# A change to a kernel

A Trainium2 kernel in raw Bass. Each change is traced through the code before it is run; then its result is given, and at the end why.

## The kernel

This version passes the check below. Parts that the changes do not touch are left out, as marked.

~~~python
from contextlib import ExitStack
import concourse.bass as bass
from concourse import mybir
ALU = mybir.AluOpType
ACT = mybir.ActivationFunctionType
AX_X = mybir.AxisListType.X
F32 = mybir.dt.float32
BF16 = mybir.dt.bfloat16
I32 = mybir.dt.int32
U32 = mybir.dt.uint32
P = 128
SAMPLES = 64
# ... lines 13 to 15 left out
T = IMG + TXT
D = 256
KD = D // P
QUAD = 4
NQ = SAMPLES // QUAD
C = QUAD * T
KTOK = 768 // P
INNER = 512
J = INNER // P
NS = 16
RANK = 64
TAPS = 4
EPS = 1e-5
COL_B1, COL_B2, COL_CW, COL_CB, COL_DTB, COL_DS, COL_AL = 0, 4, 8, 24, 28, 32, 36
COLS = COL_AL + J * NS
class Memory:
    def __init__(self, nc, ctx, prefix):
        self.nc, self.ctx, self.prefix = nc, ctx, prefix
        self.semaphores = []
    def sb(self, name, shape, dt=F32):
        return self.ctx.enter_context(self.nc.sbuf_tensor(self.prefix + name, shape, dt))
    def ps(self, name, shape, dt=F32):
        return self.ctx.enter_context(self.nc.psum_tensor(self.prefix + name, shape, dt))
    def sem(self, name):
        self.semaphores.append(self.ctx.enter_context(self.nc.semaphore(self.prefix + name)))
        return self.semaphores[-1]
def layer_norm_stats(e, tile, stats, mv, veps, sem, base, spare):
    for s in range(QUAD):
        ins = e.bn_stats(stats[0:T, s, :], tile[0:T, s, :])
    ins.then_inc(sem, 1)
    e.wait_ge(sem, base + 1)
    e.memset(spare, 0.0)
    for s in range(QUAD):
        ins = e.bn_aggr(mv[0:T, s, :], stats[0:T, s, :])
    ins.then_inc(sem, 1)
    e.wait_ge(sem, base + 2)
    e.tensor_scalar(veps[0:T, :], mv[0:T, :, 1], EPS, None, ALU.add).then_inc(sem, 1)
def mixer_phase(nc, io, idf, h_out):
    with ExitStack() as ctx:
        m = Memory(nc, ctx, "m_")
        tokw = m.sb("tokw", [P, KTOK, D])
        w1 = m.sb("w1", [P, KD, INNER])
        w2 = m.sb("w2", [P, KD, INNER])
        xpw = m.sb("xpw", [P, J, 96])
        dtw = m.sb("dtw", [RANK, INNER])
        wo = m.sb("wo", [P, J, D])
        cols = m.sb("cols", [P, COLS])
        brow = m.sb("brow", [1, 2, D])
        nega = m.sb("nega", [P, J * NS])
        ones = m.sb("ones", [1, P])
        sel = m.sb("sel", [96, 2 * NS, P], BF16)
        half = m.sb("half", [P, QUAD])
        patches = m.sb("patches", [P, KTOK, QUAD * ROWS])
        fresh = m.sb("fresh", [P, QUAD, D])
        h = m.sb("h", [P, QUAD, D])
        u = [m.sb(f"u{b}", [P, J, QUAD, T]) for b in (0, 1)]
        gate = [m.sb(f"gate{b}", [P, J, QUAD, T]) for b in (0, 1)]
        delta = [m.sb(f"delta{b}", [P, J, QUAD, T]) for b in (0, 1)]
        du = [m.sb(f"du{b}", [P, J, QUAD, T]) for b in (0, 1)]
        bc = [m.sb(f"bc{b}", [96, C], BF16) for b in (0, 1)]
        stats = m.sb("stats", [P, QUAD, 6])
        mv = m.sb("mv", [P, QUAD, 2])
        spare = m.sb("spare", [1, 1])
        veps = m.sb("veps", [P, QUAD])
        rstd = m.sb("rstd", [P, QUAD])
# ... lines 81 to 95 stand in the diff
        pp = [m.ps(f"pp{b}", [P, 512]) for b in (0, 1)]
        weights = m.sem("weights")
        patch_in = m.sem("patch_in")
        text_in = m.sem("text_in")
        kept = m.sem("kept")
        back = m.sem("back")
        stored = m.sem("stored")
        consts = m.sem("consts")
        dconsts = m.sem("dconsts")
        aconsts = m.sem("aconsts")
        proj = m.sem("proj")
        a_gate = m.sem("a_gate")
        a_dt = m.sem("a_dt")
        d_tok = m.sem("d_tok")
        d_ln = m.sem("d_ln")
        g_rstd = m.sem("g_rstd")
        d_xn = m.sem("d_xn")
# ... lines 113 to 119 stand in the diff
        a_sp = m.sem("a_sp")
        d_sp = m.sem("d_sp")
        t_b = m.sem("t_b")
        t_c = m.sem("t_c")
        a_bs = m.sem("a_bs")
        a_cs = m.sem("a_cs")
        a_da = m.sem("a_da")
        g_dbu = m.sem("g_dbu")
        d_scan = m.sem("d_scan")
        d_hc = m.sem("d_hc")
        t_y = m.sem("t_y")
        d_yg = m.sem("d_yg")
# ... lines 132 to 137 stand in the diff
            if q < 1:
                return {-2: 0, -1: 3, 0: 3 + PRE}[q]
            return q * (PRE + POST) + (3 + PRE - POST) - (3 if q == NQ - 1 else 0)
        def use(q, k):
            at = q - (2 if k in (TOK, XT, XT + 1) else 1)
            if isinstance(at, int) and at == -2:
                return (TOK, XT, XT + 1).index(k)
            if isinstance(at, int) and at < 1:
                return during(at) + k
            late = isinstance(at, int) and at == NQ - 2 and k > TOK
            return during(at) + (POST + k - (1 if late else 0))
        def out_use(q, r):
            if isinstance(q, int) and q == NQ - 1:
                return during(NQ - 1) + POST + r
            return during(q + 1) + r
        block = ctx.enter_context(nc.Block())
        @block.sync
        def _(sp):
            sp.dma_start(tokw[:], io["tokw"].rearrange("(k p) n -> p k n", p=P)).then_inc(weights, 16)
            sp.dma_start(w1[:], io["w1"].rearrange("(k p) n -> p k n", p=P)).then_inc(weights, 16)
            sp.dma_start(w2[:], io["w2"].rearrange("(k p) n -> p k n", p=P)).then_inc(weights, 16)
            sp.dma_start(xpw[:], io["xpw"].rearrange("(k p) n -> p k n", p=P)).then_inc(weights, 16)
            sp.dma_start(dtw[:], io["dtw"]).then_inc(weights, 16)
            sp.dma_start(wo[:], io["wo0"].rearrange("(k p) n -> p k n", p=P)).then_inc(weights, 16)
            sp.dma_start(cols[:], io["cols"]).then_inc(weights, 16)
            sp.dma_start(brow[:], io["brow"][:, 0:2, :]).then_inc(weights, 16)
            def quad_of(tensor, q):
                return tensor[bass.ds(q * QUAD, QUAD), :, :].rearrange("s t d -> t s d")
            def load(q):
                if not first(q):
                    sp.wait_ge(proj, use(q - 1, TOK) + 1)
                sp.dma_start(patches[:], io["patches"][bass.ds(q, 1), :, :, :].rearrange("q p k n -> p (q k) n"))\
                    .then_inc(patch_in, 16)
                if not first(q):
                    sp.wait_ge(kept, 16 * q)
                    sp.wait_ge(d_xn, q)
                sp.dma_start(fresh[IMG:T, :, :], quad_of(io["txt"], q)).then_inc(text_in, 16)
            def keep(q):
                sp.wait_ge(d_tok, q + 1)
                sp.dma_start(quad_of(h_out, q), fresh[0:T, :, :]).then_inc(kept, 16)
            def fetch(q):
                if not first(q):
                    sp.wait_ge(stored, 16 * q)
                sp.wait_ge(kept, 16 * (q + 1))
                sp.dma_start(h[0:T, :, :], quad_of(h_out, q)).then_inc(back, 16)
            def store(q):
                sp.wait_ge(d_h, 2 * q + 2)
                sp.dma_start(quad_of(h_out, q), h[0:T, :, :]).then_inc(stored, 16)
            load(0)
            for q in (0, 1):
                keep(q)
                load(q + 1)
            fetch(0)
            keep(2)
            load(3)
            with sp.Fori(1, NQ - 3) as q:
                store(q - 1)
                fetch(q)
                keep(q + 2)
                load(q + 3)
            for q in range(NQ - 3, NQ):
                store(q - 1)
                fetch(q)
                if q + 2 < NQ:
                    keep(q + 2)
            store(NQ - 1)
            sp.wait_ge(stored, 16 * NQ)
        @block.gpsimd
        def _(pool):
            pool.memset(ones[:], 1.0).then_inc(consts, 1)
            pool.memset(half[:], -0.5).then_inc(consts, 1)
            pool.memset(sel[:], 0.0).then_inc(consts, 1)
            for b in (0, 1):
                pool.memset(da[b][:, :, :, 0:1], 0.0).then_inc(consts, 1)
            pool.memset(upad[:, :, :, 0:TAPS - 1], 0.0).then_inc(consts, 1)
            pool.wait_ge(consts, 6)
            for a in range(3):
                part = sel[32 * a:32 * a + 32, :, :]
                pool.affine_select(out=part, in_=part, compare_op=ALU.not_equal, fill=1.0, base=0,
                                   pattern=[[-1, 2 * NS], [0, P]], channel_multiplier=1).then_inc(consts, 1)
            def pre_a(slot, q):
                if slot == 11:
                    pool.wait_ge(d_ln, q * 3 + 3)
                    pool.tensor_tensor(rstd[0:T, :], veps[0:T, :], half[0:T, :], ALU.pow).then_inc(g_rstd, 1)
# ... lines 222 to 231 stand in the diff
                                   du[b][:].rearrange("p j s t -> p j (s t)"),
                                   bs[n % 4][:, :].unsqueeze(1).to_broadcast([P, J, C]), ALU.mult).then_inc(g_dbu, 1)
            def step(n, q, b, more):
                ahead(products, n, 1, q, b, more)
            run_quads(pool, lambda slot, q, b: None, pre_a, step, lambda: products(0, 0, 0))
        @block.scalar
        def _(act):
            act.wait_ge(weights, 128)
            act.activation(nega[:], cols[:, COL_AL:COL_AL + J * NS], ACT.Exp).then_inc(aconsts, 1)
            act.wait_ge(aconsts, 1)
            act.activation(nega[:], nega[:], ACT.Copy, scale=-1.0).then_inc(aconsts, 1)
            act.wait_ge(aconsts, 2)
            act.wait_ge(consts, 9)
            act.preload_act_table_set("natural_log_exp_and_others")
            def pre_a(slot, q):
                if slot == 15:
                    act.wait_ge(proj, use(q, XT) + KD)
                    for k in range(KD):
                        act.activation(xnt[:, k, :], pp[(XT + k) % 2][:, 0:C], ACT.Copy).then_inc(a_xnt, 1)
            def pre_b(slot, q, b):
                if slot in (5, 6):
                    for j in (2 * slot - 10, 2 * slot - 9):
                        act.wait_ge(proj, use(q, U + j) + 1)
                        if j == 0:
                            act.wait_ge(d_sp, q * 3)
                        act.activation(upad[:, j, :, TAPS - 1:], pp[(U + j) % 2][:, 0:C].rearrange("p (s t) -> p s t", s=QUAD),
                                       ACT.Identity, bias=cols[:, COL_B1 + j:COL_B1 + j + 1])\
                           .then_inc(a_upad, 1)
                        act.wait_ge(a_upad, q * J + (j + 1))
                        act.activation(u[b][:, j, :, :], upad[:, j, :, 0:T], ACT.Identity,
                                       scale=cols[:, COL_CW + j * TAPS:COL_CW + j * TAPS + 1],
                                       bias=cols[:, COL_CB + j:COL_CB + j + 1]).then_inc(a_tap, 1)
                if slot in (7, 8):
                    for j in (2 * slot - 14, 2 * slot - 13):
                        act.wait_ge(proj, use(q, G + j) + 1)
                        act.activation(gate[b][:, j, :, :].rearrange("p s t -> p (s t)"), pp[(G + j) % 2][:, 0:C],
                                       ACT.Identity, bias=cols[:, COL_B2 + j:COL_B2 + j + 1]).then_inc(a_gate, 1)
                if slot == 8:
                    act.wait_ge(d_conv, q * 3 * J + 3 * J)
                    act.activation(u[b][:], u[b][:], ACT.Sigmoid).then_inc(a_u, 1)
                    act.wait_ge(a_gate, q * J + J)
                    act.activation(gate[b][:], gate[b][:], ACT.Sigmoid)
                    act.preload_act_table_set("natural_log_exp_and_others")
                if slot in (12, 13):
                    for j in (2 * slot - 24, 2 * slot - 23):
                        act.wait_ge(proj, use(q, DT + j) + 1)
                        zin = pp[(DT + j) % 2][:, 0:C]
                        bias = cols[:, COL_DTB + j:COL_DTB + j + 1]
# ... lines 280 to 293 stand in the diff
                    act.wait_ge(g_dbu, q * NS + (n - 3))
                act.activation(bs[n % 4][:], pb[:, 0:C], ACT.Copy).then_inc(a_bs, 1)
                act.wait_ge(t_c, q * NS + (n + 1))
                if not (first(q) and n < 4):
                    act.wait_ge(d_hc, q * NS + (n - 3))
                act.activation(cs[n % 4][:], pc[:, 0:C], ACT.Copy).then_inc(a_cs, 1)
            def decays(n, q, b):
                if n == 0:
                    act.wait_ge(d_sp, q * 3 + 3)
                if not (first(q) and n < 2):
                    act.wait_ge(d_scan, q * NS + (n - 1))
                for j in range(J):
                    ins = act.activation(da[n % 2][:, j, :, 1:T], delta[b][:, j, :, 1:T], ACT.Exp,
                                         scale=nega[:, j * NS + n:j * NS + n + 1])
                ins.then_inc(a_da, 1)
            def step(n, q, b, more):
                ahead(rows, n, 2, q, b, more)
                ahead(decays, n, 1, q, b, more)
            def start():
                for n in range(2):
                    rows(n, 0, 0)
                decays(0, 0, 0)
            run_quads(act, pre_b, pre_a, step, start)
        @block.vector
        def _(dve):
            dve.wait_ge(weights, 128)
            dve.wait_ge(consts, 9)
            def pre_a(slot, q):
                if slot == 9:
                    dve.wait_ge(text_in, 16 * (q + 1))
                    dve.wait_ge(proj, use(q, TOK) + 1)
                    for r in (0, 1):
                        ins = dve.tensor_copy(fresh[0:IMG, r::2, :],
                                              pp[TOK % 2][64 * r:64 * r + IMG, :].rearrange("p (a d) -> p a d", a=2))
                    ins.then_inc(d_tok, 1)
                    dve.wait_ge(d_tok, q + 1)
                    layer_norm_stats(dve, fresh, stats, mv, veps, d_ln, q * 3, spare[:])
                if slot == 12:
                    dve.wait_ge(g_rstd, q + 1)
                    for s in range(QUAD):
                        ins = dve.tensor_scalar(xn[0:T, s, :], fresh[0:T, s, :], mv[0:T, s, 0:1], rstd[0:T, s:s + 1],
                                                ALU.subtract, ALU.mult)
                    ins.then_inc(d_xn, 1)
            def pre_b(slot, q, b):
                if slot in (5, 6):
                    for j in (2 * slot - 10, 2 * slot - 9):
                        dve.wait_ge(a_tap, q * J + (j + 1))
                        for k in range(1, TAPS):
                            if k > 1:
                                dve.wait_ge(d_conv, q * 3 * J + (3 * j + k - 1))
                            dve.scalar_tensor_tensor(out=u[b][:, j, :, :], in0=upad[:, j, :, k:k + T],
                                                     scalar=cols[:, COL_CW + j * TAPS + k:COL_CW + j * TAPS + k + 1],
                                                     in1=u[b][:, j, :, :], op0=ALU.mult, op1=ALU.add).then_inc(d_conv, 1)
# ... lines 347 to 353 stand in the diff
                        .then_inc(d_bc, 1)
                    dve.wait_ge(d_bc, q * 4 + 2)
                    dve.tensor_copy(bc[b][32:64, :], rest[32:64, :]).then_inc(d_bc, 1)
# ... lines 357 to 363 stand in the diff
                    dve.wait_ge(d_sp, q * 3 + 1)
# ... lines 365 to 377 stand in the diff
                dve.wait_ge(d_scan, q * NS + (n + 1))
                dve.wait_ge(a_cs, q * NS + (n + 1))
                v = cell[:].rearrange("p j s t -> p j (s t)")
                dve.tensor_tensor(v, v, cs[n % 4][:, :].unsqueeze(1).to_broadcast([P, J, C]), ALU.mult).then_inc(d_hc, 1)
                if n == 0 and not first(q):
                    gated(q - 1, 1 - b)
                if n in (2, 3) and not first(q):
                    residual(q - 1, n - 2)
                if n == NS - 1 and not more:
                    gated(q, b)
                    residual(q, 0)
                    residual(q, 1)
            def gated(q, b):
                dve.wait_ge(t_y, q * NS + NS)
                for j in range(J):
                    flat = u[b][:, j, :, :].rearrange("p s t -> p (s t)")
                    ins = dve.scalar_tensor_tensor(out=flat, in0=flat, scalar=cols[:, COL_DS + j:COL_DS + j + 1],
                                                   in1=py[:, j, 0:C], op0=ALU.mult, op1=ALU.add)
                ins.then_inc(d_yg, 1)
                dve.wait_ge(d_yg, q * 2 + 1)
                dve.tensor_tensor(u[b][:], u[b][:], gate[b][:], ALU.mult).then_inc(d_yg, 1)
            def residual(q, r):
                if r == 0:
                    dve.wait_ge(back, 16 * (q + 1))
                dve.wait_ge(proj, out_use(q, r) + 1)
                part = h[0:T, 2 * r:2 * r + 2, :]
                dve.tensor_tensor(part, part, pp[r][0:T, :].rearrange("p (a d) -> p a d", a=2), ALU.add).then_inc(d_h, 1)
            run_quads(dve, pre_b, pre_a, step, lambda: None)
        @block.tensor
        def _(pe):
            pe.wait_ge(weights, 128)
            pe.wait_ge(consts, 9)
            def pre_a(slot, q):
                if slot == 7:
                    pe.wait_ge(patch_in, 16 * (q + 1))
                    if not first(q):
                        pe.wait_ge(a_gate, (q - 1) * J + 3)
                    for a in (0, 1):
                        out = pp[TOK % 2][:, a * D:(a + 1) * D]
                        for k in range(KTOK):
                            pe.matmul(out, patches[:, k, a * P:(a + 1) * P], tokw[:, k, :], start=(k == 0), stop=False)
                        ins = pe.matmul(out, ones[:, :], brow[:, 0, :], start=False, stop=True)
                    ins.then_inc(proj, 1)
                if slot == 13:
                    pe.wait_ge(d_xn, q + 1)
                    for k in range(KD):
                        if not first(q):
                            pe.wait_ge(a_dt, (q - 1) * J + 3 + k)
                        elif k == 0:
                            pe.wait_ge(d_tok, 1)
                        for s in range(QUAD):
                            ins = pe.transpose(pp[(XT + k) % 2][:, s * T:(s + 1) * T], xn[0:T, s, k * P:(k + 1) * P],
                                               idf[0:T, 0:T])
                        ins.then_inc(proj, 1)
            def pre_b(slot, q, b):
                if slot in (3, 4):
                    for j in (2 * slot - 6, 2 * slot - 5):
                        if slot == 4:
                            pe.wait_ge(a_upad, q * J + (j - 1))
                        else:
                            pe.wait_ge(a_xnt, q * KD + KD)
                            if not first(q) and not one(q):
                                pe.wait_ge(d_h, (q - 2) * 2 + j + 1)
                        project(U, w1, j)
                if slot in (5, 6):
                    for j in (2 * slot - 10, 2 * slot - 9):
                        if slot == 5:
                            pe.wait_ge(a_upad, q * J + (j + 3))
                        else:
                            pe.wait_ge(a_gate, q * J + (j - 1))
                        project(G, w2, j)
                if slot == 8:
                    pe.wait_ge(a_gate, q * J + J)
                    pe.wait_ge(a_u, q + 1)
                    for j in range(J):
                        ins = pe.matmul(pp[XP % 2][0:96, 0:C], xpw[:, j, :], u[b][:, j, :, :].rearrange("p s t -> p (s t)"),
                                        start=(j == 0), stop=(j == J - 1))
                    ins.then_inc(proj, 1)
                if slot in (10, 11):
                    for j in (2 * slot - 20, 2 * slot - 19):
                        if j == 0:
                            if not (isinstance(q, int) and q == NQ - 1):
                                pe.wait_ge(d_tok, q + 2)
                            pe.wait_ge(d_bc, q * 4 + 1)
                        elif j == 1:
# ... lines 463 to 469 stand in the diff
                    ins = pe.matmul(pp[(at + j) % 2][:, 0:C], w[:, k, j * P:(j + 1) * P], xnt[:, k, :],
                                    start=(k == 0), stop=(k == KD - 1))
                ins.then_inc(proj, 1)
            def rows(n, q, b):
                if n == 0:
                    pe.wait_ge(d_bc, q * 4 + 4)
                pe.wait_ge(a_bs, q * NS + n)
                pe.matmul(pb[:, 0:C], sel[:, n, :], bc[b][:], start=True, stop=True).then_inc(t_b, 1)
                pe.wait_ge(a_cs, q * NS + n)
                pe.matmul(pc[:, 0:C], sel[:, NS + n, :], bc[b][:], start=True, stop=True).then_inc(t_c, 1)
            def step(n, q, b, more):
                ahead(rows, n, 3, q, b, more)
                if n == 0 and not first(q):
# ... lines 483 to 489 stand in the diff
                    output(q - 1, 1 - b, n)
                if n == NS - 1 and not more:
                    output(q, b, 0)
                    output(q, b, 1)
            def output(q, b, r):
                if r == 0:
                    pe.wait_ge(d_yg, q * 2 + 2)
                    if isinstance(q, int) and q == NQ - 1:
                        pe.wait_ge(d_h, 2 * q)
                    elif isinstance(q, int) and q == NQ - 2:
                        pe.wait_ge(a_dt, NQ * J)
                    else:
                        pe.wait_ge(a_xnt, (q + 3) * KD)
                for a in (0, 1):
                    out = pp[r][0:T, a * D:(a + 1) * D]
                    for j in range(J):
                        pe.matmul(out, u[b][:, j, 2 * r + a, :], wo[:, j, :], start=(j == 0), stop=False)
                    ins = pe.matmul(out, ones[:, 0:T], brow[:, 1, :], start=False, stop=True)
                ins.then_inc(proj, 1)
            def start():
                for n in range(3):
                    rows(n, 0, 0)
            run_quads(pe, pre_b, pre_a, step, start)
        used = m.semaphores
    return used
def first(q):
    return isinstance(q, int) and q == 0
def one(q):
    return isinstance(q, int) and q == 1
def ahead(work, n, by, q, b, more):
    if n + by < NS:
        work(n + by, q, b)
    elif more:
        work(n + by - NS, q + 1, 1 - b)
def run_quads(eng, pre_b, pre_a, step, start):
    def slots(slot, q, b):
        if not isinstance(q, int) or -1 <= q < NQ - 1:
            pre_b(slot, q + 1, 1 - b)
        if not isinstance(q, int) or q < NQ - 2:
            pre_a(slot, q + 2)
    def quad(q, b):
        for n in range(NS):
            step(n, q, b, not (isinstance(q, int) and q == NQ - 1))
            slots(n, q, b)
    for q in (-2, -1):
        for slot in range(NS):
            slots(slot, q, q % 2)
    start()
    quad(0, 0)
# ... lines 539 to 543 left out
def make_identity(nc, idf):
    with ExitStack() as ctx:
# ... lines 546 to 548 left out
        def _(pool):
            pool.memset(idf[:], 0.0).then_inc(made, 1)
            pool.wait_ge(made, 1)
            pool.affine_select(out=idf[:], in_=idf[:], compare_op=ALU.not_equal, fill=1.0, base=0,
# ... lines 553 to 571 left out
class Norm:
# ... lines 573 to 594 left out
    def xt_out(self, q, t, k):
        return self.xnt[:, k, bass.ds(q * C, C)]
# ... lines 597 to 615 left out
    def vector(self, dve):
# ... lines 617 to 623 left out
        def normal(q, t):
# ... lines 625 to 629 left out
            for s in range(QUAD):
                ins = dve.tensor_scalar(self.xn[b][0:T, s, :], self.h[b][0:T, s, :], self.mv[b][0:T, s, 0:1],
                                        self.rstd[b][0:T, s:s + 1], ALU.subtract, ALU.mult)
            ins.then_inc(self.d_xn, 1)
        def keep(q, t):
            b = t % 2
            dve.wait_ge(self.t_lg, q + 1)
            dve.tensor_scalar(self.kept(q), self.source(b), 1.0, None, ALU.mult).then_inc(self.d_lg, 1)
        stages = [(2, keep)] if self.sums is not None else []
        in_steps(dve, stages + [(1, normal), (0, stats)], NQ, 4)
    def tensor(self, pe, idf):
        pe.wait_ge(self.made, 2)
        def turn(q, t):
# ... lines 643 to 645 left out
            for k in range(KD):
                for s in range(QUAD):
                    ins = pe.transpose(self.pt[b][:, k, s * T:(s + 1) * T], self.xn[b][0:T, s, k * P:(k + 1) * P],
                                       idf[0:T, 0:T])
# ... lines 650 to 658 left out
    def scalar(self, act, xs=None):
        def empty(q, t):
            b = t % 2
            act.wait_ge(self.t_xt, q + 1)
            for k in range(KD):
                act.activation(self.xt_out(q, t, k), self.pt[b][:, k, 0:C], ACT.Copy)\
# ... lines 665 to 671 left out
def routed_phase(nc, io, idf, h_in, h_out):
    with ExitStack() as ctx:
# ... lines 674 to 686 left out
        with ExitStack() as inner:
# ... lines 688 to 712 left out
            def _(pe):
                norm.tensor(pe, idf)
# ... lines 715 to 717 left out
        with ExitStack() as inner:
            n = Memory(nc, inner, "rr_")
            route(nc, n, inner, idf, xs, wr, br, ones, picks, heads, weights)
        with ExitStack() as inner:
            n = Memory(nc, inner, "ra_")
            routed_attention(nc, n, inner, idf, xnt, wqkv, wo, brow, ones, picks, heads, h_in, h_out)
def route(nc, m, ctx, idf, xs, wr, br, ones, picks, heads, weights):
    S = SAMPLES
# ... lines 726 to 737 left out
    pp = m.ps("pp", [P, 512])
# ... lines 739 to 744 left out
    def _(pe):
# ... lines 746 to 750 left out
        pe.matmul(pp[:, :], ones[0:S, :], spread[:].rearrange("p s k -> p (s k)"), start=True, stop=True)\
            .then_inc(t_p, 1)
    @block.scalar
    def _(act):
        act.wait_ge(d, 3)
        act.activation(ex[:], lg[:], ACT.Exp, bias=neg[:, 0:1], accum_out=tot[:, 0:1]).then_inc(a, 1)
        act.wait_ge(d, 8)
        act.activation(ev[:, 0:ACTIVE], best[:, 0:ACTIVE], ACT.Exp, bias=neg[:, 1:2],
                       accum_out=tot[:, 2:3]).then_inc(a, 1)
        act.activation(ev[:, ACTIVE:], neg[:, 1:2], ACT.Exp).then_inc(a, 1)
    @block.vector
    def _(dve):
# ... lines 763 to 769 left out
        then(dve.scalar_tensor_tensor(out=lg[:], in0=pl[0:S, 0:HEADS], scalar=1.0 / T, in1=br[:],
                                      op0=ALU.mult, op1=ALU.add))
        then(dve.max(top[:], lg[:]))
        then(dve.tensor_scalar(neg[:, 0:1], top[:, 0:1], -1.0, None, ALU.mult))
        dve.wait_ge(a, 1)
        then(dve.reciprocal(tot[:, 1:2], tot[:, 0:1]))
        then(dve.tensor_scalar(dist[:], ex[:], tot[:, 1:2], None, ALU.mult))
        then(dve.max(best[:], dist[:]))
        then(dve.max_index(index[:], best[:], dist[:]))
        then(dve.tensor_scalar(neg[:, 1:2], best[:, 0:1], -1.0, None, ALU.mult))
        dve.wait_ge(a, 3)
        then(dve.scalar_tensor_tensor(out=tot[:, 3:4], in0=ev[:, ACTIVE:], scalar=float(HEADS - ACTIVE),
                                      in1=tot[:, 2:3], op0=ALU.mult, op1=ALU.add))
        then(dve.reciprocal(tot[:, 0:1], tot[:, 3:4]))
        then(dve.tensor_scalar(pick[:, 0:ACTIVE], ev[:, 0:ACTIVE], tot[:, 0:1], None, ALU.mult))
        then(dve.tensor_copy(pick[:, ACTIVE:], index[:, 0:ACTIVE]))
        then(dve.tensor_tensor(spread[:], idf[0:S, 0:S].unsqueeze(2).to_broadcast([S, S, 2 * ACTIVE]),
                               pick[:].unsqueeze(1).to_broadcast([S, S, 2 * ACTIVE]), ALU.mult))
        dve.wait_ge(t_p, 1)
        then(dve.tensor_copy(picks[:].rearrange("p s k -> p (s k)"), pp[:, :]))
        then(dve.tensor_copy(heads[:], picks[:, :, ACTIVE:]))
def routed_attention(nc, m, ctx, idf, xnt, wqkv, wo, brow, ones, picks, heads, h_in, h_out):
# ... lines 792 to 859 left out
    def _(act):
        act.wait_ge(g_one, 4)
        def project(s, t):
            act.wait_ge(t_qkv, s * 2 + 1)
            wait(act, t_sc, s - 1)
            act.activation(qk[t % 2][:].rearrange("p x t -> p (x t)"), pqk[:, 0:C], ACT.Copy).then_inc(a_qk, 1)
# ... lines 866 to 869 left out
        def weights(s, t):
            act.wait_ge(d_sh, s + 1)
            wait(act, t_tr, s - 1)
            act.activation(pr[t % 2][0:T, :, :], sh[t % 2][0:T, :, :], ACT.Exp, scale=DH ** -0.5).then_inc(a_ex, 1)
        def turned(s, t):
            act.wait_ge(t_tr, s + 1)
            wait(act, t_o, s - 1)
            act.activation(prt[t % 2][0:T, :, :].rearrange("p a t -> p (a t)"), ptr[0:T, 0:C], ACT.Copy)\
# ... lines 878 to 884 left out
    def _(dve):
        def select(s, t):
            wait(dve, t_qkv, (s - 1) * 2)
            for a in range(A):
                head = dve.value_load(heads[0:1, bass.ds(s, 1), a:a + 1].rearrange("p s a -> p (s a)"), min_val=0, max_val=HEADS - 1)
                ins = dve.tensor_scalar(wsel[t % 2][:, :, :, a, :],
                                        wqkv[:, :, bass.ds(head, 1), :].rearrange("p k h (x d) -> p k (h x) d", x=3),
                                        picks[:, bass.ds(s, 1), a:a + 1].rearrange("p s a -> p (s a)"), None, ALU.mult)
# ... lines 893 to 903 left out
        def normal(s, t):
# ... lines 905 to 909 left out
            dve.tensor_tensor(o[t % 2][0:T, :, :], po3[:, :, 0:DH],
                              rec[0:T, :].unsqueeze(2).to_broadcast([T, A, DH]), ALU.mult).then_inc(d_o, 1)
# ... lines 912 to 920 left out
    def _(pe):
        pe.wait_ge(g_one, 4)
        def project(s, t):
# ... lines 924 to 928 left out
            for c in range(4):
                out = pqk[:, c * T:(c + 1) * T]
                part = w[:, :, c // 2, 2 * (c % 2):2 * (c % 2) + 2, :].rearrange("p k a d -> p k (a d)")
                pe.matmul(out, part[0:1, KD, :], ones[0:1, 0:T], start=True, stop=False)
                for k in range(KD):
                    ins = pe.matmul(out, part[:, k, :], x[:, k, :], start=False, stop=(k == KD - 1))
            ins.then_inc(t_qkv, 1)
            wait(pe, a_v, s)
            part = w[:, :, 2, :, :].rearrange("p k a d -> p k (a d)")
            pe.matmul(pv[0:T, 0:D], ones[0:1, 0:T], part[0:1, KD, :], start=True, stop=False)
            for k in range(KD):
                ins = pe.matmul(pv[0:T, 0:D], x[:, k, :], part[:, k, :], start=False, stop=(k == KD - 1))
            ins.then_inc(t_qkv, 1)
        def scores(s, t):
            pe.wait_ge(a_qk, s + 1)
            wait(pe, d_sh, s)
            for a in range(A):
                rows = slice(DH * (a % 2), DH * (a % 2) + DH)
# ... lines 947 to 949 left out
        def turn_weights(s, t):
            pe.wait_ge(a_ex, s + 1)
            wait(pe, a_tr, s)
            for a in range(A):
                ins = pe.transpose(ptr[0:T, a * T:(a + 1) * T], pr[t % 2][0:T, 2 * (a % 2) + a // 2, :], idf[0:T, 0:T])
# ... lines 955 to 963 left out
        def turn_out(s, t):
            pe.wait_ge(d_o, s + 1)
            wait(pe, a_ot, s)
            for k in range(KD):
                ins = pe.transpose(pot[:, k * T:(k + 1) * T],
                                   o[t % 2][0:T, 2 * k:2 * k + 2, :].rearrange("p a d -> p (a d)"), idf[0:T, 0:T])
# ... lines 970 to 981 left out
def grouped_phase(nc, io, idf, h_in, h_out):
    with ExitStack() as ctx:
        m = Memory(nc, ctx, "g_")
        xnt = m.sb("xnt", [P, KD, SAMPLES * T])
        with ExitStack() as inner:
# ... lines 987 to 1000 left out
            def _(pe):
                norm.tensor(pe, idf)
# ... lines 1003 to 1005 left out
        with ExitStack() as inner:
            grouped_attention(nc, Memory(nc, inner, "ga_"), inner, io, idf, xnt, h_in, h_out)
def grouped_attention(nc, m, ctx, io, idf, xnt, h_in, h_out):
# ... lines 1009 to 1123 left out
    def _(act):
# ... lines 1125 to 1130 left out
        def place_keys(p, t):
# ... lines 1132 to 1135 left out
            for g in range(KV):
                rows = slice(32 * g, 32 * g + 32)
# ... lines 1138 to 1140 left out
        def weigh(r):
            def work(s, t):
                act.wait_ge(d_sh, s * 4 + (r + 1))
                wait(act, t_tr, s * 4 + (r - 1))
                act.activation(pr[r % 2][0:T, :, :], sh[r % 2][0:T, :, :], ACT.Exp, scale=DH ** -0.5).then_inc(a_ex, 1)
            return work
        def turned(r):
            def work(s, t):
                act.wait_ge(t_tr, s * 4 + (r + 1))
                wait(act, t_o, s * 4 + (r - 1))
                act.activation(prt[r % 2][0:T, :, :].rearrange("p a t -> p (a t)"), ptr[0:T, 0:C], ACT.Copy)\
                    .then_inc(a_tr, 1)
            return work
        def out_turned(x):
            def work(s, t):
                act.wait_ge(t_ot, s * 2 + (x + 1))
                wait(act, t_out, s - 1)
                act.activation(ot[t % 2][:, 4 * x:4 * x + 4, :].rearrange("p k t -> p (k t)"), pot[:, 0:C], ACT.Copy)\
# ... lines 1159 to 1164 left out
    def _(dve):
        dve.wait_ge(weights, 96)
        def rotation(out, sem):
            a, b = (pq[x][:, 0:C].rearrange("p (s t) -> p s t", s=QUAD) for x in (0, 1))
            c, s = (x[:].unsqueeze(1).to_broadcast([P, QUAD, T]) for x in (cos, sin))
            dve.tensor_tensor(out[:, 0, :, :], a, c, ALU.mult)
            dve.tensor_tensor(out[:, 1, :, :], b, s, ALU.mult)
            dve.tensor_tensor(out[:, 2, :, :], a, s, ALU.mult)
            dve.tensor_tensor(out[:, 3, :, :], b, c, ALU.mult).then_inc(sem, 1)
# ... lines 1174 to 1183 left out
        def shift(r):
            def work(s, t):
                dve.wait_ge(t_sc, s * 4 + (r + 1))
                sc = psc[0:T, 0:C].rearrange("p (a t) -> p a t", a=KV)
# ... lines 1188 to 1193 left out
        def normal(r):
            def work(s, t):
# ... lines 1196 to 1200 left out
                dve.tensor_tensor(o[t % 2][0:T, r::REP, :], po3[:, :, 0:DH],
                                  rec[0:T, :].unsqueeze(2).to_broadcast([T, KV, DH]), ALU.mult).then_inc(d_o, 1)
# ... lines 1203 to 1215 left out
    def _(pe):
        pe.wait_ge(weights, 96)
        pe.wait_ge(g_made, 8)
        def project(w, cols):
            for a in (0, 1):
                for k in range(KD):
                    ins = pe.matmul(pq[a][:, 0:C], w[:, k, a, :], xnt[:, k, cols], start=(k == 0), stop=(k == KD - 1))
            return ins
        def project_keys(p, t):
# ... lines 1225 to 1227 left out
            project(wk, bass.ds(p * T, C)).then_inc(t_k, 1)
        def project_queries(p, t):
# ... lines 1230 to 1233 left out
            project(wq[:, :, r, :, :], bass.ds((p - r) * T, C)).then_inc(t_q, 1)
# ... lines 1235 to 1240 left out
        def scores(r):
            def work(s, t):
# ... lines 1243 to 1248 left out
                out = psc[0:T, 0:C]
# ... lines 1250 to 1255 left out
        def turn_weights(r):
            def work(s, t):
                pe.wait_ge(a_ex, s * 4 + (r + 1))
                wait(pe, a_tr, s * 4 + r)
                for g in range(KV):
                    ins = pe.transpose(ptr[0:T, g * T:(g + 1) * T], pr[r % 2][0:T, g, :], idf[0:T, 0:T])
# ... lines 1262 to 1273 left out
        def turn_out(x):
            def work(s, t):
                pe.wait_ge(d_o, s * 4 + 4)
                wait(pe, a_ot, s * 2 + x)
                for k in range(4):
                    c = 4 * x + k
                    ins = pe.transpose(pot[:, k * T:(k + 1) * T], o[t % 2][0:T, 2 * c:2 * c + 2, :].rearrange("p a d -> p (a d)"),
                                       idf[0:T, 0:T])
# ... lines 1282 to 1306 left out
class RouterNorm(Norm):
    def __init__(self, m, pt, plg, wr, logits, x_out):
        xt = [m.sb(f"rxt{b}", [P, KD, C]) for b in (0, 1)]
# ... lines 1310 to 1333 left out
    def tensor(self, pe, idf):
        pe.wait_ge(self.wr_in, 16)
        def turn(q, t):
# ... lines 1337 to 1339 left out
            for k in range(KD):
                for s in range(QUAD):
                    ins = pe.transpose(self.pt[b][:, k, s * T:(s + 1) * T], self.xn[b][0:T, s, k * P:(k + 1) * P],
                                       idf[0:T, 0:T])
# ... lines 1344 to 1354 left out
def expert_phase(nc, io, idf, h_in, out, x_dram, places, answers):
    with ExitStack() as ctx:
# ... lines 1357 to 1361 left out
        with ExitStack() as inner:
# ... lines 1363 to 1387 left out
            def _(pe):
                norm.tensor(pe, idf)
# ... lines 1390 to 1395 left out
        with ExitStack() as inner:
            experts(nc, Memory(nc, inner, "ex_"), inner, io, idf, gates, put, get, h_in, out, x_dram, places, answers)
def choose(nc, m, ctx, logits, gates, put, get):
    S, E = SAMPLES, EXPERTS
# ... lines 1400 to 1414 left out
    before = m.sb("before", [P, 2, GROUPS, IN_GROUP + 1, E])
# ... lines 1416 to 1428 left out
    def _(pool):
        pool.iota(order[:], [[0, S], [-1, E]], base=E, channel_multiplier=0).then_inc(g, 1)
        for half in (0, 1):
            part = base[:, half * S // 2:(half + 1) * S // 2, :]
            pool.iota(part, [[CAP, HALF_GROUPS], [0, IN_GROUP], [CHUNK, E]], base=half * EXPERTS * CHUNK - 1,
# ... lines 1434 to 1441 left out
    def _(act):
        act.wait_ge(d, 5)
        act.activation(shifted[0:T, :, :], shifted[0:T, :, :], ACT.Exp).then_inc(a, 1)
# ... lines 1445 to 1453 left out
    def _(dve):
# ... lines 1455 to 1461 left out
        full = (slice(0, T), slice(None), slice(None))
# ... lines 1463 to 1472 left out
        then(dve.tensor_tensor(probs[full], shifted[full], wide(recip), ALU.mult))
        for k in (0, 1):
            src = (probs, left)[k]
            gate = small[0:T, 4 + k, :]
            then(dve.tensor_reduce(gate, src[full], AX_X, ALU.max))
            then(dve.tensor_tensor(rank[full], src[full], wide(gate), ALU.is_equal))
            then(dve.tensor_tensor(rank[full], rank[full], orderf[full], ALU.mult))
# ... lines 1480 to 1482 left out
            if k == 0:
                then(dve.scalar_tensor_tensor(out=left[full], in0=work[full], scalar=-2.0, in1=probs[full],
                                              op0=ALU.mult, op1=ALU.add))
        then(dve.memset(before[0:T, 0, :, 0, :], 0.0))
        for k in (0, 1):
# ... lines 1488 to 1496 left out
            then(dve.scalar_tensor_tensor(out=work[full], in0=pos[full], scalar=float(CAP), in1=mask[k][full],
                                          op0=ALU.is_le, op1=ALU.mult))
            then(dve.tensor_reduce(keep[0:T, k, :], work[full], AX_X, ALU.add))
            then(dve.tensor_tensor(pos[full], pos[full], basef[full], ALU.add))
            then(dve.tensor_tensor(work[full], work[full], pos[full], ALU.mult))
            then(dve.tensor_reduce(row[0:T, k, :], work[full], AX_X, ALU.add))
            then(dve.tensor_tensor(gates[0:T, k, :], small[0:T, 4 + k, :], keep[0:T, k, :], ALU.mult))
            S2 = S // 2
            then(dve.tensor_copy(get[0:T, 0:S2, k], row[0:T, k, 0:S2]))
            then(dve.scalar_tensor_tensor(out=small[0:T, 6, S2:S], in0=keep[0:T, k, S2:S], scalar=-float(SLOTS // 2),
                                          in1=row[0:T, k, S2:S], op0=ALU.mult, op1=ALU.add))
            then(dve.tensor_copy(get[0:T, S2:S, k], small[0:T, 6, S2:S]))
            then(dve.tensor_scalar(keep[0:T, k, :], keep[0:T, k, :], -1.0, 1.0, ALU.mult, ALU.add))
            then(dve.tensor_tensor(keep[0:T, k, :], keep[0:T, k, :], sparef[0:T, k, :], ALU.mult))
            then(dve.tensor_tensor(put[0:T, :, k], row[0:T, k, :], keep[0:T, k, :], ALU.add))
def experts(nc, m, ctx, io, idf, gates, put, get, h_in, out, x_dram, places, answers):
# ... lines 1513 to 1538 left out
    a_u = m.sem("a_u")
# ... lines 1540 to 1631 left out
    def _(act):
# ... lines 1633 to 1636 left out
        def gelu(c, t):
            for f in range(FT):
                act.wait_ge(t_u, c * FT + (f + 1))
                act.activation(hid[t % 2][:, f, :], pu[f % 2][:], ACT.Gelu_apprx_tanh).then_inc(a_u, 1)
        halves(act, [(1, gelu), (0, empty)])
    @block.vector
    def _(dve):
# ... lines 1644 to 1650 left out
        def combine(q, t):
            b = t % 2
            dve.wait_ge(back[b], slot_uses(q, t, MOVES + 16) + MOVES + 16)
            for k in (0, 1):
                for s in range(QUAD):
# ... lines 1656 to 1658 left out
                    dve.scalar_tensor_tensor(out=tile, in0=got[b][0:T, s, k, :],
                                             scalar=gates[0:T, k, bass.ds(q * QUAD + s, 1)], in1=tile,
                                             op0=ALU.mult, op1=ALU.add).then_inc(d_c, 1)
# ... lines 1662 to 1666 left out
    def _(pe):
        def turn(c, t):
# ... lines 1669 to 1674 left out
            for k in range(KD):
                for g in range(HALF_GROUPS):
                    ins = pe.transpose(pt[:, k, g * P:(g + 1) * P], tok[b][:, g, k * P:(k + 1) * P], idf[:, :])
            ins.then_inc(t_t, 1)
        def up(c, t):
            b = t % 2
            pe.wait_ge(a_t, c * 2 + 2)
            for f in range(FT):
                wait(pe, a_u, c * FT + (f - 1))
# ... lines 1684 to 1687 left out
        def down(c, t):
            b = t % 2
            pe.wait_ge(a_u, c * FT + FT)
# ... lines 1691 to 1705 left out
def build(nc, io, out, scratch, rows):
    with ExitStack() as ctx:
        idf = ctx.enter_context(nc.sbuf_tensor("idf", [P, P], F32))
        used = make_identity(nc, idf)
        used = used + mixer_phase(nc, io, idf, scratch[0])
        clear_semaphores(nc, used)
        routed_phase(nc, io, idf, scratch[0], scratch[1])
        grouped_phase(nc, io, idf, scratch[1], scratch[2])
        expert_phase(nc, io, idf, scratch[2], out, *rows)
def kernel(**inputs):
# ... lines 1716 to 1725 left out
    data = {
# ... lines 1727 to 1730 left out
        "xpw": a["L0_attn_x_proj_w"], "dtw": a["L0_attn_dt_proj_w"], "wo0": a["L0_attn_Wo"],
# ... lines 1732 to 1763 left out
~~~

## The check

Each version is built for the chip and then run in the instruction-level simulator with its race detector on. The run must end, and the outputs must be finite and agree with the reference within bounds. A version can fail by a data race, a semaphore race, a deadlock, NaN or inf, wrong values, a read of memory that it has not written, or a refusal by the build. The simulator fills memory that was never written with NaN and refuses most reads of bytes that still belong to an earlier tile.

## Change 1, to the kernel above

~~~diff
--- before.py
+++ after.py
@@ -81,15 +81,15 @@
         xn = m.sb("xn", [P, QUAD, D])
         xnt = m.sb("xnt", [P, KD, C])
         upad = m.sb("upad", [P, J, QUAD, T + TAPS - 1])
-        dts = m.sb("dts", [RANK, C])
-        rest = m.sb("rest", [P, C])
         absz = m.sb("absz", [P, J, QUAD, T])
         lnw = m.sb("lnw", [P, J, QUAD, T])
+        rest = lnw[:, 2, :, :].rearrange("p s t -> p (s t)")
+        dts = lnw[0:RANK, 3, :, :].rearrange("p s t -> p (s t)")
         cs = [m.sb(f"cs{b}", [P, C]) for b in range(4)]
         bs = [m.sb(f"bs{b}", [P, C]) for b in range(4)]
         da = [m.sb(f"da{b}", [P, J, QUAD, T]) for b in (0, 1)]
         dbu = [m.sb(f"dbu{b}", [P, J, QUAD, T]) for b in (0, 1)]
-        hs = [m.sb(f"hs{b}", [P, J, QUAD, T]) for b in (0, 1)]
+        hs = [m.sb(f"hs{b}", [P, J, QUAD, T]) for b in range(3)]
         py = m.ps("py", [P, J, 512])
         pb = m.ps("pb", [P, 512])
         pc = m.ps("pc", [P, 512])
@@ -113,7 +113,7 @@
         a_xnt = m.sem("a_xnt")
         a_upad = m.sem("a_upad")
         a_tap = m.sem("a_tap")
-        g_du = m.sem("g_du")
+        d_du = m.sem("d_du")
         d_conv = m.sem("d_conv")
         a_u = m.sem("a_u")
         d_bc = m.sem("d_bc")
@@ -132,6 +132,8 @@
         d_h = m.sem("d_h")
         U, G, TOK, XP, DT, XT = 0, 4, 8, 9, 10, 14
         PRE, POST = 16, 2
+        def state_buffer(n, b):
+            return (b * NS + n) % 3
         def during(q):
             if not isinstance(q, int):
                 return q * (PRE + POST) + (3 + PRE - POST)
@@ -222,10 +224,7 @@
             def products(n, q, b):
                 pool.wait_ge(a_bs, q * NS + (n + 1))
                 if n == 0:
-                    pool.wait_ge(d_sp, q * 3 + 3)
-                    pool.wait_ge(a_u, q + 1)
-                    pool.tensor_tensor(du[b][:], delta[b][:], u[b][:], ALU.mult).then_inc(g_du, 1)
-                    pool.wait_ge(g_du, q + 1)
+                    pool.wait_ge(d_du, q + 1)
                 if not (first(q) and n < 2):
                     pool.wait_ge(d_scan, q * NS + (n - 1))
                 pool.tensor_tensor(dbu[n % 2][:].rearrange("p j s t -> p j (s t)"),
@@ -280,14 +279,17 @@
                         act.activation(absz[:, j, :, :].rearrange("p s t -> p (s t)"), zin, ACT.Abs, bias=bias)
                         act.activation(delta[b][:, j, :, :].rearrange("p s t -> p (s t)"), zin, ACT.Relu, bias=bias)\
                             .then_inc(a_dt, 1)
-                if slot == 13:
-                    act.wait_ge(a_dt, q * J + J)
-                    act.activation(absz[:], absz[:], ACT.Exp, scale=-1.0).then_inc(a_sp, 1)
-                    act.wait_ge(a_sp, q * 3 + 1)
-                    w = upad[:, :, :, TAPS - 1:]
-                    act.activation(w, absz[:], ACT.Identity, bias=1.0).then_inc(a_sp, 1)
-                    act.wait_ge(a_sp, q * 3 + 2)
-                    act.activation(lnw[:], w, ACT.Ln).then_inc(a_sp, 1)
+                    part = slice(2 * slot - 24, 2 * slot - 22)
+                    w = upad[:, part, :, TAPS - 1:]
+                    at = q * 6 + (slot - 12) * 3
+                    act.wait_ge(a_dt, q * J + (2 * slot - 22))
+                    act.activation(absz[:, part], absz[:, part], ACT.Exp, scale=-1.0).then_inc(a_sp, 1)
+                    act.wait_ge(a_sp, at + 1)
+                    act.activation(w, absz[:, part], ACT.Identity, bias=1.0).then_inc(a_sp, 1)
+                    act.wait_ge(a_sp, at + 2)
+                    if slot == 13:
+                        act.wait_ge(d_bc, q * 4 + 4)
+                    act.activation(lnw[:, part], w, ACT.Ln).then_inc(a_sp, 1)
             def rows(n, q, b):
                 act.wait_ge(t_b, q * NS + (n + 1))
                 if not (first(q) and n < 4):
@@ -347,7 +349,7 @@
                 if slot == 10:
                     dve.wait_ge(proj, use(q, XP) + 1)
                     src = pp[XP % 2]
-                    dve.tensor_copy(dts[:], src[0:RANK, 0:C])
+                    dve.tensor_copy(dts, src[0:RANK, 0:C])
                     dve.tensor_copy(bc[b][0:32, :], src[64:96, 0:C]).then_inc(d_bc, 1)
                     dve.wait_ge(d_bc, q * 4 + 1)
                     dve.tensor_tensor(rest[32:64, :], src[64:96, 0:C], bc[b][0:32, :], ALU.subtract)\
@@ -357,7 +359,7 @@
                     dve.wait_ge(d_bc, q * 4 + 3)
                     dve.tensor_tensor(bc[b][64:96, :], rest[32:64, :], bc[b][32:64, :], ALU.subtract).then_inc(d_bc, 1)
                 if slot == 14:
-                    dve.wait_ge(a_sp, q * 3 + 3)
+                    dve.wait_ge(a_sp, q * 6 + 6)
                     w = upad[:, :, :, TAPS - 1:]
                     dve.scalar_tensor_tensor(out=absz[:], in0=w, scalar=-1.0, in1=absz[:],
                                              op0=ALU.add, op1=ALU.subtract).then_inc(d_sp, 1)
@@ -365,13 +367,17 @@
                     dve.tensor_tensor(lnw[:], lnw[:], absz[:], ALU.subtract).then_inc(d_sp, 1)
                     dve.wait_ge(d_sp, q * 3 + 2)
                     dve.tensor_tensor(delta[b][:], delta[b][:], lnw[:], ALU.add).then_inc(d_sp, 1)
+                    dve.wait_ge(d_sp, q * 3 + 3)
+                    dve.wait_ge(a_u, q + 1)
+                    dve.tensor_tensor(du[b][:], delta[b][:], u[b][:], ALU.mult).then_inc(d_du, 1)
             def step(n, q, b, more):
-                cell = hs[n % 2]
+                cell = hs[state_buffer(n, b)]
                 flat = cell[:].rearrange("p j s t -> p (j s t)")
                 dve.wait_ge(a_da, q * NS + (n + 1))
                 dve.wait_ge(g_dbu, q * NS + (n + 1))
-                if not (first(q) and n < 2):
-                    dve.wait_ge(t_y, q * NS + (n - 1))
+                back_by = 2 if b == 0 and n < 2 else 3
+                if not (first(q) and n < 3):
+                    dve.wait_ge(t_y, q * NS + (n + 1 - back_by))
                 dve.tensor_tensor_scan(flat, da[n % 2][:].rearrange("p j s t -> p (j s t)"),
                                        dbu[n % 2][:].rearrange("p j s t -> p (j s t)"), 0.0,
                                        ALU.mult, ALU.add).then_inc(d_scan, 1)
@@ -463,7 +469,7 @@
                             pe.wait_ge(d_bc, q * 4 + 2)
                         else:
                             pe.wait_ge(a_dt, q * J + (j - 1))
-                        pe.matmul(pp[(DT + j) % 2][:, 0:C], dtw[:, j * P:(j + 1) * P], dts[:],
+                        pe.matmul(pp[(DT + j) % 2][:, 0:C], dtw[:, j * P:(j + 1) * P], dts,
                                   start=True, stop=True).then_inc(proj, 1)
             def project(at, w, j):
                 for k in range(KD):
@@ -483,7 +489,7 @@
                     pe.wait_ge(d_yg, q * 2 - 1)
                 pe.wait_ge(d_hc, q * NS + (n + 1))
                 for j in range(J):
-                    ins = pe.matmul(py[:, j, 0:C], idf[:, :], hs[n % 2][:, j, :, :].rearrange("p s t -> p (s t)"),
+                    ins = pe.matmul(py[:, j, 0:C], idf[:, :], hs[state_buffer(n, b)][:, j, :, :].rearrange("p s t -> p (s t)"),
                                     start=(n == 0), stop=(n == NS - 1))
                 ins.then_inc(t_y, 1)
                 if n in (0, 1) and not first(q):
~~~

### Trace

1. The hunks in order.
 - Memory: `dts` and `rest` become views of `lnw` (rows 3 and 2), and `hs` grows from 2 to 3 buffers.
 - Semaphores: `g_du` is replaced by `d_du`.
 - `state_buffer(n, b) = (b * NS + n) % 3` is added.
 - GpSimd `products` loses the `du` multiply and waits on `d_du`.
 - Scalar slots 12 and 13 each run Exp, Identity and Ln over half of J, so `a_sp` counts 6 per quad. Slot 13 also waits on `d_bc`.
 - Vector slot 10 writes the view. Slot 14 waits `a_sp` at `q * 6 + 6` and forms `du`. The scan picks its buffer by `state_buffer` and waits on `t_y` with `back_by`.
 - Tensor reads the `dts` view and `hs[state_buffer(n, b)]`.

2. The `hs` rotation.
 - For b=0 the buffers are n%3: n=0,1,2 give 0,1,2, and n=13,14,15 give 1,2,0.
 - For b=1 they are (n+1)%3: n=0,1,2 give 1,2,0, and n=13,14,15 give 2,0,1.
 - From b=0 to b=1 the cycle continues: n=0 takes buffer 1, last used at n=13, a distance of 3.
 - From b=1 to b=0, n=0 takes 0 (last used at n=14, distance 2), n=1 takes 1 (n=15, distance 2), and n=2 takes 2 (n=13, distance 5).
 - `back_by = 2 if b == 0 and n < 2 else 3` gives exactly 2, 2 and 3 there.

3. Do the waits mean those steps are finished?
 - At q=1, b=1, n=0 the wait is `t_y >= 16 - 2 = 14`, so steps 0..13 of quad 0 are read. Step 13 was the last user.
 - At q=2, b=0, n=0 it is 31, which covers step 14 of quad 1. At n=1 it is 32, covering step 15.
 - At q=0, n=3 it is 1, covering step 0; n=0,1,2 use untouched buffers.
 - At q=15, b=1, n=15 it is 253, covering step 12, and both n=12 and n=15 take buffer 1.
 - Each `t_y` increment follows a Tensor wait on `d_hc`, so the in-place multiply is covered too. The driver loop's lines are left out, but two-way buffers such as `u[b]` already need b to alternate.

4. Did the looser `t_y` wait protect anything else? `gated` keeps `dve.wait_ge(t_y, q * NS + NS)` before reading `py`. Tensor restarts `py` only after `d_yg`. The `cs` buffers are guarded by `d_hc`, while `da` and `dbu` are guarded by `d_scan`. None used the old wait.

5. The `lnw` views, first write. In slot 10 Vector writes `dts` (partitions 0:64, row 3) and `rest[32:64]` (row 2), which do not overlap. Could the previous quad still be using `lnw`? Its last reader is the add into `delta` on Vector, which is now followed by `dve.wait_ge(d_sp, q * 3 + 3)`. Scalar's Ln of that quad was awaited by `a_sp >= q*6+6`. Nothing is outstanding.

6. The Ln that overwrites the views.
 - In slot 12, part is slice(0,2): rows 0 and 1 only.
 - In slot 13, part is slice(2,4), which covers both views. Are all `dts` reads over? Scalar has waited `proj` for `DT + 3`, the fourth matmul, and the Trainium skill's TensorE page says matmuls complete in program order.
 - Are the `rest` reads over? The last is the subtraction carrying the fourth `d_bc` increment, and `act.wait_ge(d_bc, q * 4 + 4)` stands directly before the Ln.
 - In slot 12 rows 0:2 may meet the previous quad's Vector read. Scalar's `decays` at n=0 waited `d_sp, q * 3 + 3` for that quad; for quad 1 this happens in `start()`.

7. The half-size softplus.
 - Slot 12 waits `a_dt` at 4q+2, slot 13 at 4q+4, both matching `2 * slot - 22`.
 - `at` is 6q and 6q+3, with waits at 6q+1, 6q+2, 6q+4 and 6q+5. All increments are from Scalar, whose queue the skill's page on TensorE calls strict FIFO, so 6q+4 can only mean the slot 13 Exp.
 - Writing `upad[:, 0:2, :, 3:]` in slot 12 is earlier than before. Its convolution readers were closed in slot 8 by `d_conv` at 12q+12. The next quad's fill waits `d_sp, q * 3`.
 - Slot 13 Abs writes touch `absz[:, 2:4]`, apart from the first half. Exp and Ln are both in `natural_log_exp_and_others`, preloaded in slot 8.

8. The moved `du` product.
 - Its operands: `delta[b]` after `d_sp` 3q+3, and `u[b]` after `a_u` q+1. Both waits stand before it.
 - The overwritten `du[b]` was read by GpSimd two quads earlier in the rotation. Vector, at slot 14, has passed `g_dbu` counts of the quad between, so those reads are complete.
 - GpSimd's first product waits `d_du, q + 1`, and this replaces `d_sp` and `a_u` because it no longer reads `delta` or `u`.
 - Could Scalar overwrite `delta[b]` or `u[b]` before Vector has read them? Scalar's `rows` waits on `g_dbu`, which follows `d_du`. The chain holds before slots 5 and 12 of the overwriting quad. `gated` on Vector comes after the same `g_dbu` waits.

9. Liveness. Vector slot 14 needs Scalar slot 13 (already so before) and slot 8. Scalar slot 13 needs `d_bc` from Vector slot 10. GpSimd needs `d_du` for quad q+1 only at its step 15, after Vector's slot 14 can run: Vector's step 14 needs `g_dbu` 16q+15, issued at GpSimd step 13. Vector's step 15 needs 16q+16, issued at GpSimd step 14. For the start, `products(0,0,0)` needs `a_bs` 1 and `d_du` 1, both reachable from the prelude and `start()`. No cycle appears.

10. Legality and space. The product is an fp32 SBUF tensor_tensor with equal start partitions. The views are contiguous rows of C elements; the `dts` matmul starts at partition 0 as `dtw` does. SBUF grows by 4C for `hs` and shrinks by 2C for the views, a net of 2C fp32 values, at most 4 KiB because C fits one bank. The value of T is in left-out lines, so the total cannot be formed. PSUM is unchanged.

11. Weighing. No fault was found in ordering, counts or values. The riskiest new access is Scalar's slot 13 Ln over the bytes of `dts` and `rest`, closed by the `proj` wait for `DT + 3` and by `act.wait_ge(d_bc, q * 4 + 4)`. Next is the `hs` seam from b=1 to b=0, closed by `back_by`. The unseen total of SBUF leaves a small doubt. The forecast is a pass.

Verdict before the run: it passes the check (chance of passing: 89 in 100).

### Result

The version passed the check.

## Why change 1 passed

A near version failed with a data race:

~~~text
RaceCondition: Single-core race (core 0)
WRITE(m_lnw) without proper synchronization with prior op READ(m_lnw) which is DVE instruction #45, but this WRITE is only synchronized with DVE instructions through #43.
Prior Instruction I-2311 : DVE TensorTensor wait:S[m_d_bc]>=3 out=[dt.bfloat16@m_bc0_set+28928:[[452, 32], [1, 452]]] in=[dt.float32@m_lnw_set+58760:[[1808, 32], [1, 452]], dt.bfloat16@m_bc0_set+14464:[[452, 32], [1, 452]]] op=AluOpType.subtract  update:S[m_d_bc]++1
[cut]
~~~

From that version to this one:

~~~diff
--- before.py
+++ after.py
@@ -288,4 +288,6 @@
                     act.activation(w, absz[:, part], ACT.Identity, bias=1.0).then_inc(a_sp, 1)
                     act.wait_ge(a_sp, at + 2)
+                    if slot == 13:
+                        act.wait_ge(d_bc, q * 4 + 4)
                     act.activation(lnw[:, part], w, ACT.Ln).then_inc(a_sp, 1)
             def rows(n, q, b):
~~~

The place most easily broken is the Scalar Ln of slot 13. It writes `lnw[:, 2:4]`, and row 2 is now `rest`, which Vector still reads in slot 10.

In the near version Scalar reached that Ln after waiting on `proj` for the DT matmuls. Those matmuls wait on `d_bc` only up to `q * 4 + 2`, the increment of the Vector subtraction that writes `rest[32:64, :]`. Two later Vector instructions read `rest`: the copy into `bc[b][32:64, :]` (third increment) and the subtraction into `bc[b][64:96, :]` (fourth).

The message names the latter. I-2311 waits for `S[m_d_bc]>=3` and reads `m_lnw` at 58760 = 32 × 1808 + 2 × 452, which is partition 32, row 2. It is DVE #45, while the write is synchronized only through #43, likely the subtraction with the second increment.

The added `act.wait_ge(d_bc, q * 4 + 4)` covers both reads. The `dts` reads in row 3 were already ordered by `proj`, and slot 12 writes rows 0 and 1 only.

The deciding rule, shown by the message, is that an engine's write needs a synchronization that covers the completion of every earlier read of those bytes by another engine. Before the change `rest` was its own tensor, so Ln could not touch it.

On a chip. No chip run of this version is shown, and a pass in the simulator leaves that open.

The trace in hindsight. The forecast was right. Step 6 decided it: it found the Ln over both views and closed it with `act.wait_ge(d_bc, q * 4 + 4)`, the line the near version lacks. Recounted: `t_y` waits 14, 31, 32 and 253; `a_sp` waits 6q+1, 6q+2, 6q+4, 6q+5; seam distances 2, 2 and 5, the last waited for as 3.

With C = 452 from the message, the net growth in step 10 is 2 × 452 × 4 = 3616 bytes, within its 4 KiB bound. The pass settles that open space total. Step 3 rested the alternation of b on left-out driver lines, and step 10 lacked the value of T. Step 5 did not name the Tensor reads of the previous `dts`; `proj` and then `a_sp` order them.

To carry over. When a scratch tensor becomes a view of another tensor, list every late reader of the scratch and check that the host tensor's next writer waits for the last of them, not merely for the one whose increment reaches it through another engine.
